# A change to a kernel

A Trainium2 kernel in raw Bass. Each change is traced through the code before it is run; then its result is given, and at the end why.

## The inputs

The reference program's inputs, by name, type and shape:

~~~text
L0_attn_x: float32 [8, 512, 128]
L0_attn_W1q: float32 [128, 128]
L0_attn_b1q: float32 [128]
L0_attn_W2q: float32 [128, 128]
L0_attn_b2q: float32 [128]
L0_attn_W1k: float32 [128, 128]
L0_attn_b1k: float32 [128]
L0_attn_W2k: float32 [128, 128]
L0_attn_b2k: float32 [128]
L0_attn_W1v: float32 [128, 128]
L0_attn_b1v: float32 [128]
L0_attn_W2v: float32 [128, 128]
L0_attn_b2v: float32 [128]
L0_attn_ln_w: float32 [128]
L0_attn_ln_b: float32 [128]
L0_ffn_w_gate: float32 [352, 128]
L0_ffn_w_up: float32 [352, 128]
L0_ffn_w_down: float32 [128, 352]
L1_attn_Wq: float32 [128, 1024]
L1_attn_bq: float32 [1024]
L1_attn_Wk: float32 [128, 64]
L1_attn_bk: float32 [64]
L1_attn_Wv: float32 [128, 64]
L1_attn_bv: float32 [64]
L1_attn_Wo: float32 [1024, 128]
L1_attn_bo: float32 [128]
L1_ffn_Wg: float32 [128, 8]
L1_ffn_bg: float32 [8]
L1_ffn_W1: float32 [8, 128, 512]
L1_ffn_b1: float32 [8, 512]
L1_ffn_W2: float32 [8, 512, 128]
L1_ffn_b2: float32 [8, 128]
~~~

## The kernel

This version passes the check below. Parts that the changes do not touch are left out, as marked.

~~~python
from contextlib import ExitStack
import numpy as np
import concourse.bass as bass
from concourse import mybir
F32 = mybir.dt.float32
F32R = mybir.dt.float32r
U32 = mybir.dt.uint32
ALU = mybir.AluOpType
ACT = mybir.ActivationFunctionType
X = mybir.AxisListType.X
P = 128
EPS = 1e-5
BLOCK = 16
# ... lines 14 to 17 left out
        self.total, self.place = [0] * banks, {}
# ... lines 19 to 26 left out
        self.engine, self.semaphore, self.count = engine, semaphore, 0
# ... lines 28 to 32 left out
    def __init__(self, kind, r, k, g=None, t=None, m=None):
        self.kind, self.r, self.k, self.g, self.t, self.m = kind, r, k, g, t, m
def two_layers(nc, a, out):
    NB, S, D = a["L0_attn_x"].shape
    TT = S // P
    I0 = a["L0_ffn_w_gate"].shape[0]
    DK = a["L1_attn_Wk"].shape[1]
    H = a["L1_attn_Wq"].shape[1] // DK
# ... lines 41 to 47 left out
    SCALE1 = 1.0 / float(np.sqrt(DK))
    assert (D, DK, TT, HC, E) == (P, 64, 4, 4, 8) and H % 4 == 0
# ... lines 50 to 53 left out
    ROW = P + 1
    LANDING = 1 + 2 * TOKENS + TILES * S
    ATT = H * TT
    PAIR = 2 * TT
    BEHIND = 2
    LAG = 3
    WIDE = 6
    PARTS = 4
    HEADS = 6
# ... lines 63 to 67 left out
    WT, XT, YT, YM, TO = 4, 2, 2, 3, 8
    INSERT = {15: 8, 23: 8, 31: 7}
    assert sum(INSERT.values()) == TILES
    FIRST_BEFORE = 45
    LAST_AFTER = ATT + 8
    DIRECT = 6
# ... lines 74 to 96 stand in the diff
    SCATTER_AT = [[3, 5, 7, 9], [17, 19, 21, 23]]
    LAST_SCATTER_AT = [[0, 0, 0, 0], [1, 1, 1, 1]]
    ZERO_AT = [25 + 2 * e for e in range(E)]
    steps = [Step("pre", -1, k) for k in range(FIRST_BEFORE, ATT)]
    g_of, tile_at, count, tile = {}, {}, 0, 0
    for r in range(NB):
        for k in range(ATT):
# ... lines 104 to 106 left out
            for _ in range(INSERT.get(k, 0) if r == NB - 1 else 0):
                tile_at[tile] = count // HC
                for m in range(HC):
                    steps.append(Step("ye", r, k, count, tile, m))
# ... lines 111 to 113 left out
    for k in range(ATT, LAST_AFTER):
        steps.append(Step("post", NB - 1, k, LAST + k - ATT))
    by_g = {st.g: st for st in steps if st.g is not None}
    tile_of = {i: t for t, i in tile_at.items()}
    def head_at(k):
        return 2 * (k // PAIR) + k % 2, k % PAIR // 2
    def last_step(gh):
        r, h = divmod(gh, H)
        return g_of[r, PAIR * (h // 2) + PAIR - 2 + h % 2]
    def pair_of(st):
        return st.r * (H // 2) + st.k // PAIR
    def added(pair):
        return pair < ADDED
    def on_sum(st):
# ... lines 128 to 134 stand in the diff
    def adds_before(pair, c):
        return (TT - 1) * pair + c
    def y_of(st):
# ... lines 138 to 140 left out
    def block_end(st):
        past = behind(st, BEHIND)
        return past if past is not None and past.kind == "o" and past.k % 4 == 3 else None
    def pair_end(st, after):
        past = behind(st, BEHIND + after)
        if past is None or past.kind != "o" or past.k % PAIR != PAIR - 1:
            return None
        return past.r * (H // 2) + past.k // PAIR
    def add_event(st):
        if st.kind != "o":
            return None
        for at_, c in ADD_AT.items():
            pair, s = divmod(ATT * st.r + st.k - at_, PAIR)
            if s == 0 and 0 <= pair and added(pair):
                return pair, c
        return None
    def direct(pair):
        return pair >= (NB - 1) * (H // 2) + DIRECT
    def tile_end(st):
        past = behind(st, LAG + 1)
        return past.t if past is not None and past.kind == "ye" and past.m == HC - 1 else None
# ... lines 162 to 167 left out
    def row_steps(st):
        if st.kind == "ye":
            return []
        return [(r, k) for r, k in ((st.r - 1, st.k + ATT), (st.r, st.k)) if 0 <= r and (k < ATT or r == NB - 1 or st.r > r)]
    def head_events(st):
        if st.kind not in ("pre", "o"):
            return []
        p, s = divmod(st.k, PAIR)
        gh, events = H * st.r + 2 * p, []
        here, total = gh // 2, H // 2 * NB
# ... lines 178 to 187 left out
        if st.kind not in ("pre", "o") or st.k % PAIR != QUERY_AT + 1:
            return None
        pair = (H * st.r + 2 * (st.k // PAIR)) // 2 + 2
# ... lines 191 to 206 left out
        if st.kind not in ("pre", "o"):
# ... lines 208 to 211 left out
        if st.kind not in ("pre", "o") or st.r + 1 >= NB or st.k not in BEGIN_AT:
# ... lines 213 to 226 left out
    for st in steps:
# ... lines 228 to 231 left out
    for st in steps:
# ... lines 233 to 247 left out
    with ctx:
        def sb(name, shape, dt=F32):
            return ctx.enter_context(nc.sbuf_tensor(name, shape, dt))
        def sem(name):
            return ctx.enter_context(nc.semaphore(name))
# ... lines 253 to 260 left out
        b2v_row, lnw_row, lnb_row = sb("b2v_row", [P, P]), sb("lnw_row", [P, P]), sb("lnb_row", [P, P])
        bo_row = sb("bo_row", [P, P])
        bq, bk, bq_two = sb("bq", [P, H]), sb("bk", [P, 1]), sb("bq_two", [P, H // 2])
        bv_row, bg_row = sb("bv_row", [P, DK]), sb("bg_row", [P, E])
        ident, causal = sb("ident", [P, P]), sb("causal", [P, P])
        before, every = sb("before", [P, P]), sb("every", [P, P])
# ... lines 267 to 273 left out
        x0t, v0 = over("x0t", [P, S], 0), over("v0", [P, TT, P], 0)
# ... lines 275 to 291 left out
        k_hl, k_h1 = sb("k_hl", [P, 2, S], F32R), sb("k_h1", [P, 2, S], F32R)
        k_a, k_b = sb("k_a", [P, 2, S], F32R), sb("k_b", [P, 2, S], F32R)
        q_x = sb("q_x", [P, 2, S], F32R)
        v_w, ones = sb("v_w", [P, 2, TT, DK]), sb("ones", [P, TILE])
        wide = sb("wide", [P, WIDE, S])
# ... lines 297 to 299 left out
        total = nc.alloc_sbuf_tensor_at("total", [P, 2, 2, S], F32, offset=sum_at)
# ... lines 301 to 305 left out
        on = sb("on", [P, H // 4, S])
# ... lines 307 to 334 left out
        zeros = sb("zeros", [P, TT * ROW])
        bank = [ctx.enter_context(nc.psum_tensor(f"bank{i}", [P, S], F32)) for i in range(8)]
        ps_small, ps_first, ps_out = bank[0:SMALL], bank[4:6], bank[6:8]
        w_small, x_loaded = sem("w_small"), sem("x_loaded")
        w_q = [sem(f"w_q{i}") for i in range(2)]
        w_fp4, w_l0 = [sem(f"w_fp4_{i}") for i in range(3)], sem("w_l0")
        consts, ones_set = sem("consts"), sem("ones_set")
        split_h, split_l, bias_set = sem("split_h"), sem("split_l"), sem("bias_set")
        w_staged = [sem(f"w_staged{i}") for i in range(4)]
        expert_h, expert_l = sem("expert_h"), sem("expert_l")
        w_stored = [sem(f"w_stored{i}") for i in range(4)]
        small_full = [sem(f"small_full{i}") for i in range(SMALL)]
# ... lines 347 to 356 stand in the diff
        inverted, inverse_stored = sem("inverted"), sem("inverse_stored")
        inv_loaded = [sem(f"inv_loaded{i}") for i in range(2)]
        normed = sem("normed")
        logits_ready, gate_exp, picked = sem("logits_ready"), sem("gate_exp"), sem("picked")
        routed, numbered, scattered = sem("routed"), sem("numbered"), sem("scattered")
        zeroed = [sem(f"zeroed{i}") for i in range(2)]
        table_set, tile_hi = sem("table_set"), sem("tile_hi")
        wt_loaded = [sem(f"wt_loaded{i}") for i in range(WT)]
        xm_loaded = [sem(f"xm_loaded{i}") for i in range(XT)]
        to_set, y_scattered = sem("to_set"), [sem(f"y_scattered{i}") for i in range(TO)]
        yab_loaded = [sem(f"yab_loaded{i}") for i in range(NB)]
        resident, out_ready, stored = sem("resident"), sem("out_ready"), sem("stored")
# ... lines 369 to 375 stand in the diff
        stage_vg = raw[:, 2, DK:2 * DK + E]
        stage_gate, stage_up = wide[:, 0, 0:IC * P], wide[:, 1, 0:IC * P]
# ... lines 378 to 393 left out
        def _(sp):
            def early(dst, src):
                sp.dma_start(dst, src).then_inc(w_l0, 16)
# ... lines 397 to 400 left out
            for n, (dst, src) in enumerate(((stage_gate, a["L0_ffn_w_gate"]), (stage_up, a["L0_ffn_w_up"]))):
                full = P * (IC - 1)
                sp.dma_start(dst[:, 0:full].rearrange("p (c k) -> p c k", c=IC - 1),
                             src[0:full, :].rearrange("(c p) k -> p c k", p=P)).then_inc(w_fp4[n], 16)
                sp.dma_start(dst[0:IW[-1], full:], src[full:, :]).then_inc(w_fp4[n], 16)
# ... lines 406 to 410 left out
            for t, w in ((b2v_row, "L0_attn_b2v"), (lnw_row, "L0_attn_ln_w"), (lnb_row, "L0_attn_ln_b")):
# ... lines 412 to 415 left out
            def stage_expert(j):
# ... lines 417 to 420 left out
                dst = stage[:, j % 4, :]
                sp.dma_start(dst.rearrange("p (c f) -> p c f", c=HC) if second else dst, src).then_inc(w_staged[j % 4], 16)
# ... lines 423 to 425 left out
            def load_inverse(pair):
                sp.wait_ge(normed, max(pair - 1, 0))
                for b in range(2):
                    sp.dma_start(inv[DK * b:DK * b + DK, pair % 2, :], scratch_r[2 * (pair % 2) + b].partition_broadcast(DK))\
                      .then_inc(inv_loaded[pair % 2], 16)
            def sums_and_inverses(r, k):
                for p in range(H // 2):
                    pair = r * (H // 2) + p
# ... lines 434 to 436 left out
                    later = SUM_LATER if added(pair) else 0
                    if k == PAIR * p + 12 + later:
# ... lines 439 to 442 left out
                        if added(pair):
# ... lines 444 to 448 left out
                    if k == PAIR * p + 12 + later and p % 2 == 1:
# ... lines 450 to 452 left out
                        if added(pair):
# ... lines 454 to 456 left out
                    if k == PAIR * p + 17 + later and p % 2 == 1:
                        for i in range(2):
                            sp.wait_ge(inv_loaded[i], four * 32)
                        sp.wait_ge(inverted, four + 1)
                        sp.dma_start(scratch_r.rearrange("g (p n) -> (g p) n", p=32), sums[:, 0, :]).then_inc(inverse_stored, 16)
# ... lines 462 to 467 stand in the diff
                    gh, here = 2 * pair + b, slice(DK * b, DK * b + DK)
                    if gh >= HEADS:
                        sp.wait_ge(first_full, last_step(gh - HEADS) + 1)
                    for half in range(2):
                        sp.dma_start(q_hh[DK * half:DK * half + DK, gh % HEADS, :].bitcast(F32), q_x[here, pair % 2, :].bitcast(F32))\
# ... lines 473 to 495 left out
            def store_out(n):
                if n < NB - 1:
                    sp.wait_ge(out_ready, n + 1)
                else:
# ... lines 500 to 505 stand in the diff
                for r, k in row_steps(st):
                    sums_and_inverses(r, k)
# ... lines 508 to 516 left out
                if st.kind in ("o", "ye") and st.r == NB - 1:
# ... lines 518 to 520 left out
                    if st.kind == "o" and st.k in WEIGHTS_AT:
                        load_tile_weights(WEIGHTS_AT.index(st.k))
                    if st.kind == "o" and st.k == ROWS_AT:
# ... lines 524 to 541 left out
        def _(pool):
            pool.memset(power[:], -0.5).then_inc(consts, 1)
# ... lines 544 to 550 left out
            pool.affine_select(out=ident[:], in_=ident[:], compare_op=ALU.not_equal, fill=1.0, base=0,
                               pattern=[[-1, P]], channel_multiplier=1).then_inc(consts, 1)
            pool.affine_select(out=causal[:], in_=causal[:], compare_op=ALU.is_ge, fill=0.0, base=0,
                               pattern=[[1, P]], channel_multiplier=-1).then_inc(consts, 1)
            pool.affine_select(out=earlier[:], in_=earlier[:], compare_op=ALU.is_gt, fill=0.0, base=0,
                               pattern=[[1, E], [-1, E]], channel_multiplier=0).then_inc(consts, 1)
            pool.affine_select(out=before[:], in_=before[:], compare_op=ALU.is_gt, fill=0.0, base=0,
                               pattern=[[1, P]], channel_multiplier=-1).then_inc(consts, 1)
            pool.wait_ge(consts, 5)
# ... lines 560 to 565 left out
            pool.memset(every[:], 1.0).then_inc(consts, 1)
            pool.memset(ones[:], 1.0)
            pool.iota(tile_no[:], [[1, TILES]], 0, 0, allow_small_or_imprecise_dtypes=True).then_inc(consts, 1)
# ... lines 569 to 577 stand in the diff
            pool.tensor_tensor(wvg_l[:], stage_vg, wvg_h[:].bitcast(F32), ALU.subtract)
            for n in range(2):
                pool.wait_ge(split_h, n + 2)
# ... lines 581 to 586 stand in the diff
            def scatter(n, b, i):
                if i == 0:
                    if n or b:
# ... lines 590 to 601 left out
                hi, lo = (w_t[:, e % WT, 2 * second + d, :] for d in range(2))
                pool.tensor_tensor(lo, stage[:, j % 4, :], hi.bitcast(F32), ALU.subtract).then_inc(expert_l, 1)
            def add(pair, c):
# ... lines 605 to 611 stand in the diff
                assert wide_at[g + 2 * c + 1] == i + 1
                pool.dma_start(total[:, pair % 2], wide[:, i:i + 2, :], accum_op=ALU.add).then_inc(add_done, 16)
            root()
            root()
            pool.wait_ge(consts, N_CONSTS)
            pool.dma_start(x_rows[E * ZONE:, :].rearrange("(p i) c -> p (i c)", p=P), zeros[:]).then_inc(zeroed[0], 16)
# ... lines 618 to 621 left out
            for st in steps:
# ... lines 623 to 626 left out
                if add_event(st) is not None:
                    add(*add_event(st))
# ... lines 629 to 648 left out
        def _(act):
            def small(dst, src):
                act.dma_start(dst, src).then_inc(w_small, 16)
# ... lines 652 to 662 left out
            def l0(n, s):
                if s == 2:
                    drain(("x0t", n), lambda ps: act.activation(x0t[:], ps[:], ACT.Identity))
                if s == 4:
                    for j, name in enumerate(("hq", "hk", "hv")):
                        drain((name, n), lambda ps: act.activation(hid0[:, j, :], ps[:], ACT.Gelu, bias=b0[:, j:j + 1]))
                if s == 6:
                    for j, name in enumerate(("qt", "kt")):
                        drain((name, n), lambda ps: act.activation(qk0[:, j, :], ps[:], ACT.Identity,
                                                                   bias=b0[:, 3 + j:4 + j]))
                if s == 8:
                    for j in range(TT - 1):
                        ps, _ = filled(act, ("s0", n, j))
                        act.activation(s0t[:, j, P * (j + 1):], ps[:, P * (j + 1):], ACT.Identity, scale=SCALE0)\
                           .then_inc(s0_spread, 1)
                if s == 10:
                    drain(("o0", n), lambda ps: act.activation(v0[:], ps[:].rearrange("p (i d) -> p i d", i=TT),
                                                               ACT.Identity))
                if s == 14:
                    drain(("xqt", n), lambda ps: act.activation(xqt[:], ps[:], ACT.Identity))
# ... lines 683 to 685 left out
                if s in (20, 22, 24, 26):
# ... lines 687 to 690 left out
                    def out_of(ps):
                        act.activation(hqt[:, i % 2, 0:IC - 1, :],
                                       ps[:, 0:(IC - 1) * P].rearrange("p (c t) -> p c t", c=IC - 1), ACT.Identity)
                        return act.activation(hqt[0:last, i % 2, IC - 1, :], ps[0:last, (IC - 1) * P:IC * P],
                                              ACT.Identity)
                    drain(("ht", n, i), out_of)
            def round_q(pair):
# ... lines 698 to 701 left out
                p = pair % (H // 2)
                act.activation(q_x[:, pair % 2, :], ps[:], ACT.Identity, bias=bq_two[:, p:p + 1]).then_inc(qx_done, 1)
            def copy_m(pair):
                ps, free = filled(act, ("mt", pair))
                act.wait_ge(m_loaded[pair % 2], pair // 2 * 16)
                act.activation(mrow[:, pair % 2, :], ps[0:2 * TT, 0:P], ACT.Identity).then_inc(free, 1)
            def store_m(pair):
                read_out(act, ("mt", pair))
                at_ = (2 * pair) % HEADS
                act.dma_start(q_lm[DK:DK + 1, at_:at_ + 2, :].bitcast(F32), mrow[:, pair % 2, :].bitcast(F32))\
                   .then_inc(m_loaded[pair % 2], 16)
            def begin(use, n):
                if use == "xt":
                    ps, _ = filled(act, ("xt", n))
# ... lines 716 to 725 stand in the diff
                    if n < 2:
                        w, src = (wg0, wu0)[n][:, P * c:P * c + IW[c]], ps[:, 0:IW[c]]
                    else:
                        w, src = wd0[0:IW[c], c, :], ps[0:IW[c], 0:P]
                    act.activation(w, src, ACT.Identity).then_inc(free, 1)
            def split_expert(j):
# ... lines 732 to 735 left out
                act.activation(w_t[:, e % WT, 2 * second, :], stage[:, j % 4, :], ACT.Identity).then_inc(expert_h, 1)
            for s in range(L0_SLOTS):
                if s == 4:
                    act.wait_ge(w_l0, N_EARLY * 16)
# ... lines 740 to 742 left out
                if s == 8:
                    act.wait_ge(w_small, N_SMALL * 16)
                    for b in range(2):
                        rows = slice(DK * b, DK * b + DK)
                        act.activation(bq_two[rows, :], bq[rows, b:H:2], ACT.Identity).then_inc(bias_set, 1)
                    for wk in copies(wk_h):
                        act.activation(wk, stage_k, ACT.Identity)
                    act.activation(wvg_h[:], stage_vg, ACT.Identity).then_inc(split_h, 1)
                    for n in range(2):
                        act.wait_ge(w_q[n], 16)
                        src = raw[:, n, :].rearrange("p (h d) -> p h d", d=DK)
                        act.activation(wq_h[:, 8 * n:8 * n + 8], src, ACT.Identity).then_inc(split_h, 1)
            act.wait_ge(split_l, 2)
            act.wait_ge(bias_set, 2)
            act.wait_ge(consts, N_CONSTS)
            for st in steps:
                if st.kind in ("o", "ye"):
                    act.wait_ge(first_full, st.g + 1)
# ... lines 761 to 774 stand in the diff
                        if st.m == 0:
                            act.wait_ge(wt_loaded[st.t % WT], 48 * (st.t // WT + 1))
                        for dst in (part_h[:, y_of(st) % PARTS, :], wide[:, wide_at[st.g], :]):
                            ins = act.activation(dst, ps, ACT.Gelu_apprx_tanh, bias=b_t[:, st.t % WT, st.m:st.m + 1])
                        ins.then_inc(wide_full, 1)
# ... lines 780 to 788 left out
                    l0(n, s)
                for use, n in begin_events(st):
                    begin(use, n)
# ... lines 792 to 798 stand in the diff
                    act.activation(raw[:, pair % RAW, :], ps_out[0][:], ACT.Identity).then_inc(out_free[0], 1)
                pair = pair_end(st, 4)
                if pair is not None and added(pair):
# ... lines 802 to 808 stand in the diff
                    act.activation(sraw[:, pair % 2, :], ps_out[1][:], ACT.Identity).then_inc(out_free[1], 1)
                if st.kind == "o" and st.r == 0 and st.k in SPLIT_STEPS:
                    split_expert(SPLIT_STEPS.index(st.k))
        @block.vector
        def _(dve):
            link = Links(dve, dve_link)
            roots = [0]
            def fp4(src, dst, blocks, last, tags=(None, None, None)):
                n = blocks * BLOCK
                v = lambda t: t.rearrange("p (b k) -> p b k", k=BLOCK)
                wide_ = lambda t: t.unsqueeze(2).to_broadcast([P, blocks, BLOCK])
                peak, scale, inverse = qs[:, 0, 0:blocks], qs[:, 1, 0:blocks], qs[:, 2, 0:blocks]
                link(dve.tensor_reduce(peak, v(src), X, ALU.max, apply_absolute_value=True))
                link(dve.tensor_scalar(scale, peak, 1.0 / FP4_MAX, 1e-12, ALU.mult, ALU.max))
                link(dve.reciprocal(inverse, scale))
                link(dve.tensor_scalar(inverse, inverse, 1.0 - 2.0 ** -22, None, ALU.mult))
                if tags[0] is not None:
                    yield tags[0]
                link(dve.tensor_tensor(v(t1[:, 0:n]), v(src), wide_(inverse), ALU.mult))
# ... lines 828 to 831 left out
                link(dve.tensor_scalar(t2[:, 0:n], t2[:, 0:n], 1.0, 1.5 * 2.0 ** 22, ALU.max, ALU.mult))
                link(dve.tensor_tensor(t1[:, 0:n], t1[:, 0:n], t2[:, 0:n], ALU.add))
# ... lines 834 to 836 left out
                last(dve.tensor_tensor(v(dst), v(t1[:, 0:n]), wide_(scale), ALU.mult))
            def norm(dst, src, last, tag):
                for i in range(TT):
                    ins = dve.bn_stats(stats[:, i, :], src[:, i, :])
                link(ins)
                for i in range(TT):
                    ins = dve.bn_aggr(mv[:, i, :], stats[:, i, :])
                link(ins)
                yield tag
                var, root, half = rs[:, 0, :], rs[:, 1, :], rs[:, 2, :]
                dve.tensor_scalar(var, mv[:, :, 1], EPS, None, ALU.add).then_inc(var_set, 1)
# ... lines 848 to 850 left out
                link(dve.scalar_tensor_tensor(half, root, -0.5, root, ALU.mult, ALU.mult))
                link(dve.tensor_tensor(half, half, var, ALU.mult))
                link(dve.scalar_tensor_tensor(root, half, 1.5, root, ALU.add, ALU.mult))
                yield tag
                for i in range(TT):
                    ins = dve.tensor_scalar(dst[:, i, :], src[:, i, :], mv[:, i, 0:1], rs[:, 1, i:i + 1],
                                            ALU.subtract, ALU.mult)
                last(ins)
            def full(name):
                return filled(dve, name)
            def l0(n):
                def wide_(t):
                    return t[:].unsqueeze(1).to_broadcast([P, TT, P])
                yield 0
                dve.wait_ge(x_loaded, (n + 1) * 16)
                yield from norm(xn, xin, lambda ins: ins.then_inc(x0_done, 1), 0)
                yield 2
                dve.wait_ge(x0_done, n + 1)
                quantise = fp4(xn[:].rearrange("p i d -> p (i d)"), xq[:], TT * NBD,
                               lambda ins: ins.then_inc(xq_done, 1), (2, 4, 8))
# ... lines 871 to 874 left out
                ps, free = full(("v0", n))
                dve.tensor_tensor(v0[:], ps[:].rearrange("p (i d) -> p i d", i=TT), wide_(b2v_row), ALU.add)\
# ... lines 877 to 883 stand in the diff
                        dve.wait_ge(s0_spread, (TT - 1) * n + j + 1)
                    dve.scalar_tensor_tensor(s0t[:, j, P * j:P * j + P], ps[:, P * j:P * j + P],
                                             SCALE0, causal[:], ALU.mult, ALU.mult).then_inc(free, 1)
# ... lines 887 to 889 left out
                def down(i):
                    ps, free = full(("dn", n, i))
                    x = xres[:, n, i, :] if i == TT - 1 else xin[:, i, :]
                    dve.tensor_tensor(x, x, ps[:, 0:P], ALU.add).then_inc(free, 1)
                def attended(tag):
# ... lines 895 to 902 stand in the diff
                    if i == 0:
                        read_out(dve, ("g0", n, TT - 1))
# ... lines 905 to 907 left out
                    dve.tensor_tensor(sg[:, i, :], sg[:, i, :], ps[:, 0:I0], ALU.mult).then_inc(free, 1)
                    read_out(dve, ("u0", n, i))
                    yield from fp4(sg[:, i, :], sg[:, i, :], NBI, lambda ins: ins.then_inc(hq_done, 1), (s, s, None))
# ... lines 911 to 918 stand in the diff
                read_out(dve, ("dn", n, TT - 2))
                link(dve.tensor_tensor(xres[:, n, :, :], xin[:], v0[:], ALU.add))
# ... lines 921 to 925 left out
                yield from norm(xr[:, :, 0:P], xres[:, n, :, :], lambda ins: ins.then_inc(x1_done, 1), 28)
            def lo_q(pair):
                ps, free = full(("q", pair))
                dve.wait_ge(qx_done, pair + 1)
                for b in range(2):
                    gh, rows = 2 * pair + b, slice(DK * b, DK * b + DK)
                    h = gh % H
                    if gh >= HEADS:
                        dve.wait_ge(first_full, last_step(gh - HEADS) + 1)
                    ins = dve.scalar_tensor_tensor(q_lm[0:DK, gh % HEADS, :], ps[rows, :], bq[rows, h:h + 1],
                                                   q_x[rows, pair % 2, :].bitcast(F32), ALU.add, ALU.subtract)
                ins.then_inc(free, 1)
# ... lines 938 to 943 left out
            def begin(use, n):
                i = n % 2
                if use == "xt":
                    dve.wait_ge(xh_done, n + 1)
                    ps, free = full(("xt", n))
                    dve.tensor_tensor(x_l[:], ps[:], x_h[:].bitcast(F32), ALU.subtract).then_inc(free, 1)
                if use == "k":
                    dve.wait_ge(k_rounded, n + 1)
                    ps, free = full(("k", n))
                    dve.scalar_tensor_tensor(k_hl[DK:, i, :], ps[DK:, :], bk[DK:, 0:1],
                                             k_hl[DK:, i, :].bitcast(F32), ALU.add, ALU.subtract).then_inc(free, 1)
                if use == "vg":
                    ps, free = full(("vg", n))
                    both = ps[:, 0:TT * (DK + E)].rearrange("p (i d) -> p i d", i=TT)
                    dve.tensor_tensor(v_w[:, i, :, 0:DK], both[:, :, 0:DK],
                                      bv_row[:].unsqueeze(1).to_broadcast([P, TT, DK]), ALU.add)
                    dve.tensor_tensor(gp[:], both[:, :, DK:], bg_row[:].unsqueeze(1).to_broadcast([P, TT, E]), ALU.add)\
# ... lines 961 to 991 left out
            def slots(n):
# ... lines 993 to 997 left out
                dve.tensor_tensor(slot[:], ahead[:, n * TT:n * TT + TT, :],
                                  ps[:, 0:TT * E].rearrange("p (i e) -> p i e", i=TT), ALU.add).then_inc(free, 1)
# ... lines 1000 to 1045 left out
            def tile_in(t):
# ... lines 1047 to 1055 left out
                dve.tensor_tensor(to_u[:, t % TO, :], to_f[:], target, ALU.add).then_inc(to_set, 1)
# ... lines 1057 to 1061 left out
            def tile_out(t):
                dve.wait_ge(second_done, HC * tile_at[t] + HC)
# ... lines 1064 to 1088 left out
            def row_end(r, k):
                for half in range(3):
                    if wo_at(r, half) is not None and k == wo_at(r, half) + 1:
# ... lines 1092 to 1096 left out
                        ins = dve.tensor_tensor(xres[:, r, :, :], xres[:, r, :, :],
                                                ps[:].rearrange("p (i d) -> p i d", i=TT), ALU.add)
                        ins.then_inc(free, 1)
# ... lines 1100 to 1110 left out
                for p, at_ in norm_at(r).items():
                    if k == at_:
# ... lines 1113 to 1122 left out
                        dve.tensor_tensor(on[:, p % (H // 4), :], raw[:, pair % RAW, :], inverse, ALU.mult).then_inc(normed, 1)
            def invert(pair):
                dve.wait_ge(second_done, last_step(2 * pair + 1) + 1)
                dve.reciprocal(inv_d[:, pair % (H // 2) - DIRECT, :], ps_out[1][:]).then_inc(out_free[1], 1)
# ... lines 1127 to 1130 left out
            for s in range(L0_SLOTS):
                while tag == s:
                    tag = next(cuts, None)
                for n in {0: (0, 1), 8: (2,)}.get(s, ()):
                    src, blocks = fp4_stages[n]
                    dve.wait_ge(w_fp4[n], (2, 2, 1)[n] * 16)
                    for _ in fp4(src, src, blocks, lambda ins: ins.then_inc(wq_done, 1)):
# ... lines 1138 to 1143 left out
            for st in steps:
# ... lines 1145 to 1155 left out
                if st.kind == "ye":
                    y = y_of(st)
                    dve.wait_ge(wide_full, st.g + 1)
# ... lines 1159 to 1183 left out
        def _(pe):
# ... lines 1185 to 1197 left out
            def l0(n, s):
# ... lines 1199 to 1222 left out
                if s == 9:
                    read_out(pe, ("s0", n, TT - 1))
                    def attend(ps):
                        for i in range(TT):
                            for j in range(i + 1):
                                last = pe.matmul(ps[:, P * i:P * i + P], s0t[:, j, P * i:P * i + P], v0[:, j, :],
# ... lines 1229 to 1262 left out
            def query(pair):
                n, h = divmod(2 * pair, H)
                if h == 0:
                    read_out(pe, ("xt", n))
                into(("q", pair), lambda ps: three(ps[:], twice(wq_h[:, h:h + 2]), twice(wq_l[:, h:h + 2]),
                                                   x_h[:], x_l[:]))
            def scores_for_maximum(pair, j):
# ... lines 1270 to 1275 stand in the diff
                                                                       start=True, stop=True))
            def turn_maxima(pair):
                read_out(pe, ("mx", 2 * pair + 1, TT - 1))
# ... lines 1279 to 1286 left out
            def begin(use, n):
# ... lines 1288 to 1293 left out
                if use == "vg":
                    into(("vg", n), by_token(n, wvg_h, wvg_l, DK + E))
# ... lines 1296 to 1302 left out
            def first(st):
                if st.g:
                    pe.wait_ge(wide_full, st.g - 1)
                ps = ps_first[st.g % 2][:]
                if st.kind == "o":
                    h, c = head_at(st.k)
                    gh, n = H * st.r + h, st.r % 2
# ... lines 1310 to 1315 left out
                    pe.matmul(ps, k_hl[:, n, t], q_hh[:, gh % HEADS, :], start=True, stop=False)
                    last = pe.matmul(ps, k_h1[0:DK + 1, n, t], q_lm[0:DK + 1, gh % HEADS, :], start=False, stop=True)
# ... lines 1318 to 1329 left out
            def sum_of_added(pair):
                free_bank(("ps", pair))
                pe.wait_ge(add_done, adds_before(pair, TT - 1) * 16)
                for b in range(2):
                    for h in range(2):
                        rows, cols = slice(DK * b + TILE * h, DK * b + TILE * h + TILE), slice(S // 2 * h, S // 2 * h + S // 2)
                        last = pe.matmul(ps_out[1][rows, 0:S // 2], ones[:], total[:, pair % 2, b, cols], start=True, stop=True)
                last.then_inc(summed, 1)
            def values(st):
                n, half = st.r % 2, st.k % PAIR // TT
                pair = pair_of(st)
                if half == 0:
                    if pair and added(pair - 1):
                        sum_of_added(pair - 1)
                    free_bank(("pv", pair))
                    if st.k == TT - 1:
                        read_out(pe, ("vg", st.r))
# ... lines 1347 to 1353 stand in the diff
                            rows = slice(DK * b + TILE * d, DK * b + TILE * d + TILE)
                            last = pe.matmul(ps_out[0][rows, :], v_w[:, n, c, TILE * d:TILE * d + TILE], weights_of(c, b),
                                             start=(c == 0), stop=(c == TT - 1))
                        if added(pair):
                            last.then_inc(second_done, 1)
                if added(pair):
# ... lines 1360 to 1362 left out
                for c in range(2 * half, 2 * half + 2):
                    for b in range(2):
                        if direct(pair):
                            for d in range(2):
                                rows = slice(DK * b + TILE * d, DK * b + TILE * d + TILE)
                                last = pe.matmul(ps_out[1][rows, :], ones[:], weights_of(c, b), start=(c == 0), stop=(c == TT - 1))
                        else:
                            rows = slice(DK * b + TILE * (c % 2), DK * b + TILE * (c % 2) + TILE)
                            last = pe.matmul(ps_out[1][rows, :], ones[:], weights_of(c, b), start=(half == 0), stop=(half == 1))
                        last.then_inc(second_done, 1)
            def second(st):
# ... lines 1374 to 1379 left out
                three(ps_out[b][:], w_t[:, st.t % WT, 2, f], w_t[:, st.t % WT, 3, f],
                      part_h[:, y % PARTS, :], part_l[:, y % PARTS, :], start=(st.m == 0), stop=(st.m == HC - 1))\
                    .then_inc(second_done, 1)
            def project(r, part):
                pairs = (slice(0, 4), slice(4, 8 if r < NB - 1 else 6), slice(6, 8))[part]
                pe.wait_ge(normed, r * (H // 2) + pairs.stop)
                def fill(ps):
                    for i in range(TT):
                        for g in range(pairs.start, pairs.stop):
                            last = pe.matmul(ps[:, P * i:P * i + P], on[:, g % (H // 4), P * i:P * i + P], wo[:, g, :],
# ... lines 1390 to 1408 left out
            pe.wait_ge(consts, 1)
            for s in range(L0_SLOTS):
                if s == 3:
                    pe.wait_ge(w_l0, N_EARLY * 16)
# ... lines 1413 to 1415 left out
            pe.wait_ge(w_small, N_SMALL * 16)
            pe.wait_ge(split_l, 2)
            pe.wait_ge(consts, N_CONSTS)
            for st in steps:
# ... lines 1420 to 1434 left out
                past = behind(st, LAG)
# ... lines 1436 to 1442 left out
def kernel(**inputs):
# ... lines 1444 to 1450 left out
    bk = laid["L1_attn_bk"].reshape(64, 1)
# ... lines 1452 to 1464 left out
~~~

## The check

Each version is built for the chip and then run in the instruction-level simulator with its race detector on. The run must end, and the outputs must be finite and agree with the reference within bounds. A version can fail by a data race, a semaphore race, a deadlock, NaN or inf, wrong values, a read of memory that it has not written, or a refusal by the build. The simulator fills memory that was never written with NaN and refuses most reads of bytes that still belong to an earlier tile.

## Change 1, to the kernel above

~~~diff
--- before.py
+++ after.py
@@ -74,23 +74,23 @@
     LAST_NORM_AT = {6: ATT, 7: ATT + 3}
     LAST_WO_AT = [None, ATT, ATT + 4]
     ADDED = (NB - 1) * (H // 2) - 2
-    ADD_AT = {6: 1, 8: 2, 10: 3}
+    ADD_AT = {4: 1, 6: 2, 8: 3}
     SUM_LATER = 2
     WO_AT = [ATT - 10, ATT + 20]
     BO_AT = ATT - 8
     NORM_AT = [2 * PAIR * (p // 2) + 29 + 2 * (p % 2) for p in range(H // 2)]
     L0_AT = {1: -8, 2: -7, 3: -5, 4: -5, 5: -3, 6: -2, 7: -1, 8: -1, 9: 1, 10: 1, 13: 2, 14: 3, 15: 4, 16: 4,
-             17: 8, 19: 16, 20: 17, 21: 24, 22: 25, 23: 32, 24: 33, 25: 38, 26: 39, 27: 41}
+             17: 8, 19: 16, 20: 17, 21: 24, 22: 25, 23: 33, 24: 34, 25: 38, 26: 39, 27: 41}
     L0_SLOTS = 29
     L0_DVE = [-14, -13, -11, -10, -7, -6, -4, -2, 0, 0, 9, 10, 13, 17, 18, 21, 25, 26, 29, 30, 30, 32, 32,
-              33, 34, 37, 38, 39, 40, 42, 42, 44, 44]
+              34, 35, 37, 38, 39, 40, 42, 42, 44, 44]
     X_LOAD_AT = 45
     BEGIN_AT = {46: "xt", 48: "k", 50: "vg", 58: "rk"}
     GATE_EXP_AT = 51
     GATE_CUTS = [52, 53, 55, 56]
     SLOT_CUTS = [59, 60, 61]
     TABLE_CUTS = [61, 62, 62, 63]
-    ROWS_AT, WEIGHTS_AT = 6, [1, 5, 10, 13]
+    ROWS_AT, WEIGHTS_AT = 6, [1, 4, 8, 11]
     COMBINE_AT = [46 + 2 * n for n in range(NB)]
     SPLIT_STEPS = [6 + 3 * j for j in range(2 * E)]
     ROOT_AT = [30, 42, 51]
@@ -128,7 +128,7 @@
         return st.kind == "o" and added(pair_of(st)) and head_at(st.k)[1] == 0
     wide_at, wide_before, users = {}, {}, [None] * WIDE
     for st in steps:
-        if st.kind in ("o", "ye") and not on_sum(st):
+        if st.kind in ("o", "ye"):
             i = len(wide_at) % WIDE
             wide_at[st.g], wide_before[st.g] = i, users[i]
             users[i] = st
@@ -347,10 +347,10 @@
         small_free = [sem(f"small_free{i}") for i in range(SMALL)]
         first_full, wide_full = sem("first_full"), sem("wide_full")
         lo_done, second_done = sem("lo_done"), sem("second_done")
-        add_done, summed = sem("add_done"), sem("summed")
+        first_copied, add_done, summed = sem("first_copied"), sem("add_done"), sem("summed")
         out_free = [sem(f"out_free{i}") for i in range(OUTB)]
         s0_spread = sem("s0_spread")
-        k_rounded, xh_done, qx_done = sem("k_rounded"), sem("xh_done"), sem("qx_done")
+        k_first, k_rounded, k_copied, xh_done, qx_done = sem("k_first"), sem("k_rounded"), sem("k_copied"), sem("xh_done"), sem("qx_done")
         m_loaded = [sem(f"m_loaded{i}") for i in range(2)]
         q_copied = [sem(f"q_copied{i}") for i in range(2)]
         sums_stored, sums_loaded = [sem(f"sums_stored{i}") for i in range(2)], sem("sums_loaded")
@@ -369,7 +369,7 @@
         x1_done, x0_done, xq_done, hq_done = sem("x1_done"), sem("x0_done"), sem("xq_done"), sem("hq_done")
         wq_done, dve_link = sem("wq_done"), sem("dve_link")
         var_set, root_set = sem("var_set"), sem("root_set")
-        N_EARLY, N_SMALL, N_CONSTS = 14, 9, 13
+        N_EARLY, N_SMALL, N_TABLES, N_CONSTS = 14, 9, 10, 13
         def copies(w):
             return [w[..., d, :] for d in range(2)]
         stage_k, stage_v, stage_g = raw[:, 2, 0:DK], raw[:, 2, DK:2 * DK], raw[:, 2, 2 * DK:2 * DK + E]
@@ -462,6 +462,12 @@
                         sp.wait_ge(inverse_stored, (four + 1) * 16)
                         load_inverse(pair - 1)
                         load_inverse(pair)
+            def copy_first(pair):
+                g = ATT * (pair // (H // 2)) + PAIR * (pair % (H // 2))
+                sp.wait_ge(wide_full, g + 2)
+                if pair >= 2:
+                    sp.wait_ge(summed, pair - 1)
+                sp.dma_start(total[:, pair % 2], wide[:, wide_at[g]:wide_at[g] + 2, :]).then_inc(first_copied, 16)
             def copy_queries(pair):
                 sp.wait_ge(qx_done, pair + 1)
                 for b in range(2):
@@ -500,6 +506,8 @@
                     read_out(sp, ("wo", n, 2))
                 sp.dma_start(out[n].rearrange("(i p) d -> p i d", p=P), xres[:, n, :, :]).then_inc(stored, 16)
             for st in steps:
+                if st.kind == "o" and st.k % PAIR == 2 and added(pair_of(st)):
+                    copy_first(pair_of(st))
                 for event in head_events(st):
                     if event[0] == "q":
                         copy_queries(event[1])
@@ -569,9 +577,6 @@
             pool.iota(zone_at[:], [[ZONE, E]], 0, 0, allow_small_or_imprecise_dtypes=True).then_inc(consts, 1)
             pool.iota(ahead[:, 0, :], [[ZONE, E]], 0, 0, allow_small_or_imprecise_dtypes=True).then_inc(consts, 1)
             pool.iota(spare[:], [[S, TILES], [1, TT]], 1 + 2 * TOKENS, TT, allow_small_or_imprecise_dtypes=True).then_inc(consts, 1)
-            pool.memset(zeros[:], 0.0).then_inc(consts, 1)
-            pool.memset(k_a[:].bitcast(F32), 0.0).then_inc(consts, 1)
-            pool.memset(k_b[:].bitcast(F32), 0.0).then_inc(consts, 1)
             pool.wait_ge(split_h, 1)
             for hi, lo in zip(copies(wk_h), copies(wk_l)):
                 pool.tensor_tensor(lo, stage_k, hi.bitcast(F32), ALU.subtract)
@@ -581,6 +586,9 @@
                 src = raw[:, n, :].rearrange("p (h d) -> p h d", d=DK)
                 pool.tensor_tensor(wq_l[:, 8 * n:8 * n + 8], src, wq_h[:, 8 * n:8 * n + 8].bitcast(F32), ALU.subtract)\
                     .then_inc(split_l, 1)
+            pool.memset(zeros[:], 0.0).then_inc(consts, 1)
+            pool.memset(k_a[:].bitcast(F32), 0.0).then_inc(consts, 1)
+            pool.memset(k_b[:].bitcast(F32), 0.0).then_inc(consts, 1)
             def zero(n, e):
                 pool.dma_start(x_rows[ZONE * e + S * n:ZONE * e + S * (n + 1), :].rearrange("(p i) c -> p (i c)", p=P),
                                zeros[:]).then_inc(zeroed[n % 2], 16)
@@ -605,7 +613,7 @@
                 g = ATT * (pair // (H // 2)) + PAIR * (pair % (H // 2))
                 pool.wait_ge(wide_full, g + 2 * c + 2)
                 if c == 1:
-                    pool.wait_ge(second_done, g + 2)
+                    pool.wait_ge(first_copied, (pair + 1) * 16)
                 else:
                     pool.wait_ge(add_done, adds_before(pair, c - 1) * 16)
                 i = wide_at[g + 2 * c]
@@ -716,10 +724,11 @@
                     act.activation(x_h[:], ps[:], ACT.Identity).then_inc(xh_done, 1)
                 if use == "k":
                     ps, _ = filled(act, ("k", n))
-                    act.activation(k_hl[:, n % 2, :], ps[:], ACT.Identity, bias=bk[:, 0:1])
-                    act.activation(k_a[0:DK, n % 2, :], ps[0:DK, :], ACT.Identity, bias=bk[0:DK, 0:1])
-                    act.activation(k_b[DK:, n % 2, :], ps[DK:, :], ACT.Identity, bias=bk[DK:, 0:1])
-                    act.activation(k_h1[0:DK, n % 2, :], ps[0:DK, :], ACT.Identity, bias=bk[0:DK, 0:1]).then_inc(k_rounded, 1)
+                    act.activation(k_hl[:, n % 2, :], ps[:], ACT.Identity, bias=bk[:, 0:1]).then_inc(k_first, 1)
+                    act.wait_ge(k_first, n + 1)
+                    act.activation(k_b[DK:, n % 2, :], ps[DK:, :], ACT.Identity, bias=bk[DK:, 0:1]).then_inc(k_rounded, 1)
+                    act.activation(k_a[0:DK, n % 2, :], k_hl[0:DK, n % 2, :].bitcast(F32), ACT.Identity)
+                    act.activation(k_h1[0:DK, n % 2, :], k_hl[0:DK, n % 2, :].bitcast(F32), ACT.Identity).then_inc(k_copied, 1)
             def turned_weight(n):
                 for c in range(IC):
                     ps, free = filled(act, ("wt", n, c))
@@ -761,14 +770,14 @@
                     past = wide_before.get(st.g)
                     if past is not None:
                         act.wait_ge(second_done, past.g + 1)
-                        if past.kind == "o" and added(pair_of(past)):
+                        if on_sum(past):
+                            act.wait_ge(first_copied, (pair_of(past) + 1) * 16)
+                        if past.kind == "o" and added(pair_of(past)) and not on_sum(past):
                             act.wait_ge(add_done, adds_before(pair_of(past), head_at(past.k)[1]) * 16)
-                    if on_sum(st) and pair_of(st) >= 2:
-                        act.wait_ge(summed, pair_of(st) - 1)
                     ps = ps_first[st.g % 2][:]
                     if st.kind == "o":
-                        dst = total[:, pair_of(st) % 2, st.k % 2, :] if on_sum(st) else wide[:, wide_at[st.g], :]
-                        act.activation(dst, ps, ACT.Exp, scale=SCALE1).then_inc(wide_full, 1)
+                        ins = act.activation(wide[:, wide_at[st.g], :], ps, ACT.Exp, scale=SCALE1)
+                        ins.then_inc(wide_full, 1)
                     else:
                         if y_of(st) == 0:
                             act.wait_ge(summed, ADDED)
@@ -792,7 +801,7 @@
                 if st.kind in ("pre", "o") and st.k == GATE_EXP_AT and st.r + 1 < NB:
                     act.wait_ge(logits_ready, st.r + 2)
                     act.activation(gp[:], gp[:], ACT.Exp).then_inc(gate_exp, 1)
-                pair = pair_end(st, 1)
+                pair = pair_end(st, 0)
                 if pair is not None:
                     act.wait_ge(second_done, last_step(2 * pair + 1) + 1)
                     act.wait_ge(normed, max(pair - RAW + 1, 0))
@@ -802,7 +811,7 @@
                     act.wait_ge(summed, pair + 1)
                     act.wait_ge(sums_stored[pair % 2], 16 * (pair // 2))
                     act.activation(sraw[:, pair % 2, 0:S // 2], ps_out[1][:, 0:S // 2], ACT.Identity).then_inc(out_free[1], 1)
-                pair = pair_end(st, 2)
+                pair = pair_end(st, 1)
                 if pair is not None and not direct(pair) and not added(pair):
                     act.wait_ge(second_done, last_step(2 * pair + 1) + 1)
                     act.wait_ge(sums_stored[pair % 2], 16 * (pair // 2))
@@ -877,7 +886,7 @@
                    .then_inc(free, 1)
                 yield 8
                 if n == 0:
-                    dve.wait_ge(consts, N_CONSTS)
+                    dve.wait_ge(consts, N_TABLES)
                 for j in range(TT):
                     ps, free = full(("s0", n, j))
                     if j < TT - 1:
@@ -895,8 +904,12 @@
                     yield tag
                     read_out(dve, ("o0", n))
                     yield from norm(v0, v0, link, tag)
+                def scale_and_shift():
+                    link(dve.tensor_tensor(v0[:], v0[:], wide_(lnw_row), ALU.mult))
+                    link(dve.tensor_tensor(v0[:], v0[:], wide_(lnb_row), ALU.add))
                 if n == 0:
                     yield from attended(11)
+                    scale_and_shift()
                 for i in range(TT):
                     s = 18 + 2 * i
                     yield s
@@ -911,8 +924,8 @@
                     if i == 2 and n > 0:
                         yield from attended(s)
                 yield 24
-                link(dve.tensor_tensor(v0[:], v0[:], wide_(lnw_row), ALU.mult))
-                link(dve.tensor_tensor(v0[:], v0[:], wide_(lnb_row), ALU.add))
+                if n:
+                    scale_and_shift()
                 yield 26
                 down(TT - 2)
                 yield 26
@@ -1270,6 +1283,7 @@
                 n = 2 * pair // H
                 if 2 * pair % H == 0 and j == 0:
                     read_out(pe, ("k", n))
+                    pe.wait_ge(k_copied, n + 1)
                 pe.wait_ge(qx_done, pair + 1)
                 for b, keys in enumerate((k_a, k_b)):
                     into(("mx", 2 * pair + b, j), lambda ps: pe.matmul(ps[:], q_x[:, pair % 2, P * j:P * j + P], keys[:, n % 2, :],
@@ -1347,7 +1361,7 @@
                 pe.wait_ge(wide_full, st.g + 1)
                 def weights_of(c, b):
                     g = st.g - 3 + 2 * (c % 2) + b
-                    return total[:, pair % 2, b, :] if added(pair) and c == 0 else wide[:, wide_at[g], :]
+                    return wide[:, wide_at[g], :]
                 for c in range(2 * half, 2 * half + 2):
                     for b in range(2):
                         for d in range(2):
~~~

### Trace

1. The hunks in order.
   - Timetables: `ADD_AT` becomes {4:1, 6:2, 8:3}. L0 slots 23 and 24 move to 33 and 34, two `L0_DVE` entries move by one, and `WEIGHTS_AT` comes earlier.
   - Slots: every "o" and "ye" step now takes a `wide` slot (6 of them).
   - New semaphores: `first_copied`, `k_first`, `k_copied`. New constant: `N_TABLES` = 10.
   - SP: `copy_first` copies two wide slots into `total`.
   - Pool: three memsets move behind the weight splits. `add` with c=1 waits on `first_copied` instead of `second_done`.
   - ACT: "k" is rounded once into `k_hl`; `k_a` and `k_h1` are copied from it. Slot waits change and the `summed` wait goes. The `raw` copy, and the `sraw` copy of pairs that are not added, come one step earlier.
   - DVE: waits `N_TABLES`; `scale_and_shift` runs early for n=0.
   - PE: waits `k_copied`; `weights_of` always reads `wide`.

2. Slot numbering. For an added pair p, g=8p and the slots run g%6. Pair 0 uses 0,1,2,3,4,5,0,1; pair 1 uses 2,3,4,5,0,1,2,3. Each pair of heads begins at an even slot, so `wide_at[g]:wide_at[g]+2` never runs past 6, and the assertion `wide_at[g + 2 * c + 1] == i + 1` holds. "ye" steps come in fours and only in the last row, after all added pairs, since `ADDED` is (NB-1)*(H//2)-2. The formula for g in `copy_first` therefore equals the step's own g, namely `st.g - 2`.

3. Who writes `total` before the adds? SP waits `wide_full` g+2, meaning both c=0 exps are done, and copies F32 to F32, a plain DMA with [P,2,S] on both sides. Pool then waits `first_copied` (pair+1)*16 before the first accumulate, and each later add waits for the preceding one. Could partial counts of the next copy meet that wait? Copy p+1 waits `wide_full` 8p+10. Exp 8p+6 reuses slot g%6 and itself waits `first_copied` (p+1)*16. Copy p is thus whole before copy p+1 can issue, so only one is in flight on that semaphore. The Trainium skill's DMA page warns about two in flight sharing a count; that does not arise here.

4. Is `total` overwritten too soon? Copy p reuses the half of pair p-2. It waits `summed` p-1, which covers pairs 0..p-2; `sum_of_added` had waited for all three adds of its pair. For p=2 that is `summed`≥1, pair 0 read. The removed c=1 wait on `second_done` guarded PE's reading of `total` as weights; `weights_of` now reads only `wide`, so nothing is left to guard. The removed ACT wait guarded a write ACT no longer makes.

5. Is a wide slot overwritten too soon? Exp g+6 waits `second_done` g+1 (PE has read it) and `first_copied` (copied out). Exp g+8 overwrites c=1: `second_done` g+3 and `add_done` 3p+1. Exp g+12 overwrites c=3: 3p+3. For past "o" steps that are not added, `second_done` suffices, as their sums come from PE matmuls that increment it. `wide[:,0]` and `wide[:,1]` are also the gate and up staging; exp 0 waits `first_full` 1, issued by PE after its L0 slots.

6. Do the tighter waits form a cycle? ACT step 8p+6 waits for `values` of step 8p+3, which PE runs at step 8p+5 (`BEHIND` 2). PE's `first` there needs `wide_full` 8p+4, that is exp 8p+3, so it proceeds. `values` first runs `sum_of_added(p-1)`, needing add c=3 of pair p-1. Pool issues that at step 8p after `wide_full` 8p, so it does not need the waiting exp. Bank 6 needs the `raw` copy of pair p-1, now at ACT step 8p+1. Bank 7 needs `sraw` of pair p-2 at ACT step 8p-3. All precede 8p+6.

7. `raw` at `pair_end(st, 0)`: ACT step 8p+9 waits `second_done` 8p+8, from PE step 8p+9. PE's `first` there needs `wide_full` 8 of that pair's count, already given by exp 8p+7. `normed` for pair-RAW comes from `NORM_AT`, before the steps that need it. The small-bank work PE does in that step stands in left-out lines, so whether it needs a later ACT step is not visible.

8. SP can delay ACT now. Its `copy_first` at step 8p+2 comes ahead of that step's other events. Printed earlier events need only earlier ACT work: sums of pair p-2 at step 8p-2, for instance, need the `sraw` of step 8p-3. The expert-staging places are left out.

9. Key rounding. `k_hl` is written, `k_first` n+1 is awaited, `k_b` reads PSUM, then `k_rounded` releases DVE. Does ACT still touch the bank while DVE reads it? No: `k_a` and `k_h1` now read `k_hl[0:DK]`, while DVE rewrites `k_hl[DK:]`, other partitions. Rounding an already rounded value leaves it. PE gets `k_copied` n+1 in the first `scores_for_maximum` of the row; those scores produce the maxima the row's `first` uses, so that wait stands ahead in PE's stream. Operands keep matching partitions and dtypes.

10. Constants. The printed increments are power, four selects (the wait for 5 agrees), `every`, `tile_no`, `zone_at`, `ahead`, `spare`: 10, then the three memsets make 13. All on Pool in one order, so 10 covers `causal`. Pool now waits `split_h` before the memsets; ACT gives `split_h` inside the L0 slots and waits `N_CONSTS` only after them, while DVE needs only 10. No circle arises. Writers of `k_a`, `k_b` and the reader of `zeros` still wait for 13.

11. `scale_and_shift` for n=0 follows a `norm` whose last operation is linked, and both new operations are linked. Are `lnw_row` and `lnb_row` loaded? They are loaded in one loop with `b2v_row`, already used at the v0 drain. Its body and semaphore are left out. No printed line rewrites `v0` between slots 11 and 24 for n=0.

12. Weighing: no printed line gives a fault. The riskiest new access is the reuse of wide slots 8p and 8p+1 six steps later, closed by `act.wait_ge(first_copied, (pair_of(past) + 1) * 16)` beside `second_done`. What remains is a possible hang through unprinted small-bank or staging order. The forecast is a pass.

Verdict before the run: it passes the check (chance of passing: 71 in 100).

### Result

The version failed with a semaphore race.

~~~text
SemaphoreRace: Pool (I-2597) increments semaphore 136:add_done from 48 to 64 and is not ordered after Activation (I-3960)'s wait for it >= 48, which can be met by Pool (I-2589) (incremented it to 48) and also by this update: on hardware the wait may pass after either.
~~~

## Trying a fix

The add that raises `add_done` from 48 to 64 is the fourth: `add(1, 1)`. The ACT wait for 48 is on `adds_before(0, TT - 1) * 16`, before an exp reuses a slot of pair 0's third add. Pool I-2589 is that third add. In `add`, only c above 1 waits for its predecessor. The old c=1 wait, `second_done` g+2, came from `values` after `sum_of_added(pair - 1)`, which waits for the preceding pair's adds. The change replaced it by `first_copied`; `copy_first` needs only exps and, from pair 2, `summed` pair-1, which covers pairs up to pair-2. Step 4 overlooked this second service. The repair must order each pair's first add after the preceding pair's last; waiting on `add_done` at the issuing add covers ACT's and PE's waits together.

~~~diff
--- before.py
+++ after.py
@@ -615,6 +615,5 @@
                 if c == 1:
                     pool.wait_ge(first_copied, (pair + 1) * 16)
-                else:
-                    pool.wait_ge(add_done, adds_before(pair, c - 1) * 16)
+                pool.wait_ge(add_done, adds_before(pair, c - 1) * 16)
                 i = wide_at[g + 2 * c]
                 assert wide_at[g + 2 * c + 1] == i + 1
~~~

For c=1 the wait becomes 48 times the pair, so every add follows all counted increments; pair 0 waits for zero. The awaited add stands four steps earlier in Pool's stream, so no cycle appears. The new `first_copied` is safe: copy p+1 needs exp 8p+9, which follows ACT's wait for copy p at exp 8p+6. The remaining risk is a second fault hidden in the moved timetables or left-out small-bank order. Chance of passing: 82 in 100.

The patched version passed the check.

The run confirms that the one shared wait removes the race; the patched version was not run on a chip. It cures the fault: each pair's first add now waits for the preceding pair's last, and pair 0 waits for zero. It gives up only the overlap of those two adds, which the kernel before the change did not have either. Every hunk stays, but no run tested one alone.

## Why change 1 failed

The message applies this rule: an increment that a wait did not count must be ordered after that wait, or after the increments that it counted. Before the change, `sum_of_added` stood in PE's stream ahead of the matmuls that release Pool, so the order came through PE.

A chip could be harmed (not run). The Trainium skill's DMA page says each of 16 engines posts its own +1, and reports stale data on trn2 when two in-flight DMAs share a semaphore. ACT could overwrite a slot still being read, or PE could read an incomplete `total`.

The trace in hindsight. Step 4 was right that the removed `second_done` wait guarded PE's reading of `total`, and went wrong in concluding that "nothing is left to guard". It did not follow what PE must finish before `second_done` reaches g+2.

Step 3 asked the right question, but only of `first_copied`. Its line "each later add waits for the preceding one" holds within a pair but does not carry across pairs: `if c == 1:` takes the branch without an `add_done` wait. Running add (0, 3) and then add (1, 1) by hand shows the gap.

Step 5, and step 4 where it said that `sum_of_added` "had waited for all three adds of its pair", took the `add_done` thresholds as proof that particular adds had landed, which holds only if the increments of one add cannot mix with those of the next. Step 12's "no printed line gives a fault" is false, since the branch `if c == 1:` and its new wait are printed; its forecast rested on these. The patched version makes those thresholds good again.

To carry over. When a change replaces a wait in front of a DMA, follow what the old wait implied transitively, and check for every wait on a shared semaphore, across iterations too, that each increment which the wait does not count is ordered after that wait or after the increments that it counts.
